# A change to a kernel

A Trainium2 kernel in raw Bass. Each change is traced through the code before it is run; then its result is given, and at the end why.

## The kernel

This version passes the check below. Parts that the changes do not touch are left out, as marked.

~~~python
from contextlib import ExitStack
import concourse.bass as bass
from concourse import mybir
F32 = mybir.dt.float32
I32 = mybir.dt.int32
ALU = mybir.AluOpType
ACT = mybir.ActivationFunctionType
AX = mybir.AxisListType
P = 128
D = 128
H = 4
C = D // H
T = 8
G = P * T
U = 4
UP = 10
R = 5
HC = C + 1
WC = H * HC + H
NA = 48
DW = D + H
PITCH = 144
# ... lines 23 to 26 left out
LAST = 2
REAL = 12500
SPAN = 2 * P
# ... lines 30 to 36 stand in the diff
    def __add__(self, n):
        return Group(self.j, self.c + n, self.u)
    def times(self, a, b=0):
        return a * self.c + b if self.j is None else self.j * (self.u * a) + (a * self.c + b)
    def use(self, a, b, ring=U):
        at = a * (self.c // ring) + b
        return at if self.j is None else self.j * (a * (self.u // ring)) + at
    def at_least(self, n):
        return self.j is not None or self.c >= n
def node_loop(eng, pairs, stages):
    def steps(j, numbers):
        for c in numbers:
            for stage, lag in stages:
                if j is not None or 0 <= c - lag < pairs:
                    stage(Group(j, c - lag, UP))
    steps(None, range(UP))
    with eng.Fori(0, pairs // UP - 1) as j:
# ... lines 54 to 71 stand in the diff
    def part(j, steps, last):
        held, used = [], 0
        for table, width, lag, limit in wants:
            lo, hi = max(steps[0] - lag, 0), min(last - lag, limit)
            n = max(hi - lo, 0) * width
            while len(pool) < used + n:
                pool.append(eng.alloc_register(f"{tag}_{len(pool)}"))
            regs, used = pool[used:used + n], used + n
            if n:
                eng.load(regs, table[0:1, bass.ds(lo * width if j is None else j * (U * width) + lo * width, n)])
            held.append((lo, width, regs))
        def near(k, g):
            lo, width, regs = held[k]
            return regs[(g.c - lo) * width:(g.c - lo + 1) * width]
        for c in steps:
            step(Group(j, c), near)
# ... lines 88 to 96 left out
def wait_alone(eng, waits, sem, value):
    eng.wait_ge(sem, value)
    eng.sem_inc(waits, 1)
class Chain:
    def __init__(self, eng, sem):
        self.eng, self.sem, self.base, self.n = eng, sem, 0, 0
    def at(self, base, n=0):
        self.base, self.n = base, n
    def mark(self, ins):
        self.n += 1
        ins.then_inc(self.sem, 1)
    def link(self, ins):
        self.mark(ins)
        self.eng.wait_ge(self.sem, self.base + self.n)
# ... lines 111 to 117 stand in the diff
    tiles_of_last = -(-last_edges // P)
    def tiles(g):
        return tiles_of_last if g.j is None and g.c == groups - 1 else T
    ctx = ExitStack()
    with ctx:
        def sb(name, shape, dt=F32):
            return ctx.enter_context(nc.sbuf_tensor(name, shape, dt))
        def pb(name, shape):
            return ctx.enter_context(nc.psum_tensor(name, shape, F32))
        xl_table = nc.dram_tensor("xl_table", (nodes, DW), F32, kind="Internal").ap()
# ... lines 128 to 131 left out
        rows = [sb(f"rows{s}", [P, T, PITCH]) for s in range(U)]
        ident = sb("ident", [P, P])
        iota_i = sb("iota_i", [P, P], I32)
        node_row = sb("node_row", [P, P])
        ids_i = sb("ids_i", [P, blocks], I32)
        node_id = sb("node_id", [P, blocks])
        w_lr = sb("w_lr", [P, 2 * D + H])
# ... lines 139 to 154 left out
        starts = sb("starts", [1, groups + EXTRA + 2], I32)
        spots = groups // U + LAST
        homes = sb("homes", [1, spots + 2], I32)
# ... lines 158 to 164 stand in the diff
        xr_more = sb("xr_more", [P, D])
        node_of = [sb(f"node_of{s}", [P, G]) for s in range(2)]
        edge_of = [sb(f"edge_of{s}", [P, T, P]) for s in range(2)]
        relu_h = [sb(f"relu_h{s}", [P, T, D]) for s in range(2)]
        prod = sb("prod", [P, T, D])
        wmsg = [sb(f"wmsg{s}", [P, T, WC]) for s in range(2)]
# ... lines 171 to 182 left out
        ph = [pb(f"ph{s}", [P, T, D]) for s in range(2)]
        pT1, pT2 = pb("pT1", [P, 512]), pb("pT2", [P, 512])
        pA = [pb(f"pA{s}", [P, 512]) for s in range(2)]
# ... lines 186 to 193 left out
        back = pT1[:, 3 * P:3 * P + 2 * H]
        weights = by_head(pT1[:, 2 * P:2 * P + H * T])
        near_row = pT2[:, T * NA:T * NA + P]
        pick = pA[1][0:1, 256:256 + WC]
        pens_across = pA[0][0:H, 256:256 + 2 * P]
        lr_bank = [t[:, :, :].rearrange("p t d -> p (t d)").rearrange("p (b k) -> p b k", b=2) for t in ph]
        firsts_bank = pA[0][:, 0:groups]
        pool_waits, pe_waits, v_waits, sp_waits, act_waits = (
            nc.alloc_semaphore(n) for n in ("pool_waits", "pe_waits", "v_waits", "sp_waits", "act_waits"))
        sems = {}
        def S(name):
            if name not in sems:
                sems[name] = nc.alloc_semaphore(name)
            return sems[name]
# ... lines 208 to 218 left out
        sums_blocks = sums_table[0:nodes, :].rearrange("(j q p b) k -> j p q b k", q=UP, b=2, p=P)
        def slots(t, width=D):
            flat = t[:, 0:G].bitcast(F32) if t in dst_row else \
# ... lines 222 to 227 stand in the diff
        ring_w = (slots(edge_of[0], DW) + slots(edge_of[1], DW))[0:R]
        ring_c = (slots(node_of[0]) + slots(node_of[1]))[0:R]
# ... lines 230 to 233 left out
        xr_pair, e_self_pair, sums_pair = split(xr[:, 0:blocks, :]), split(e_self), split(sums)
# ... lines 235 to 239 left out
        with nc.Block() as block:
            @block.sync
# ... lines 242 to 247 stand in the diff
                    s = q.c % (2 * R)
# ... lines 249 to 257 stand in the diff
                        sp.wait_ge(S("xr_ready"), q.times(1, 1))
                        sp.dma_start(xr_rows[:, bass.ds(q.times(1, 1 - R), R), :], xr_of[:, bass.ds(q.times(1, 1 - R), R), :])\
# ... lines 260 to 262 left out
            def _(pool):
                pool.memset(ident[:, :], 0.0).then_inc(S("ident0"), 1)
                pool.wait_ge(S("ident0"), 1)
                pool.affine_select(out=ident[:, :], in_=ident[:, :], compare_op=ALU.not_equal, fill=1.0,
                                   base=0, pattern=[[-1, P]], channel_multiplier=1).then_inc(S("ident_ready"), 1)
                pool.iota(iota_i[:, :], pattern=[[1, P]], base=0, channel_multiplier=0).then_inc(S("iota_ready"), 1)
# ... lines 269 to 286 left out
                link(pool.memset(att_heads[:, :], 0.0))
# ... lines 288 to 298 stand in the diff
                def across(q):
                    pe.wait_ge(S(f"x_in{q.c % (2 * R)}"), q.use(16, 16, 2 * R))
                    if q.at_least(2):
                        pe.wait_ge(S("xT_ready"), q.times(1, -1))
                    for b in range(2):
                        ins = pe.transpose((pT1, pT2)[q.c % 2][:, b * P:(b + 1) * P], ring_x[q.c % (2 * R)][:, b, :],
                                           ident[:, :])
                    ins.then_inc(S("x_taken"), 1)
                def product(q):
                    pe.wait_ge(S("xT_ready"), q.times(1, 1))
# ... lines 309 to 314 left out
                    for b in range(2):
                        ins = pe.matmul(lr_bank[q.c % 2][:, b, 0:DW + D], ring_a[q.c % R][:, b, :], w_lr[:, :],
# ... lines 317 to 323 left out
            def _(act):
# ... lines 325 to 329 left out
                ends = a["dst"][1:1 + groups * G].rearrange("(o g e) -> o g e", o=1, e=G)
# ... lines 331 to 336 left out
                for first in range(real, nodes, P):
                    n = min(P, nodes - first)
                    act.dma_start(x1_table[first:first + n, :], win[0:n, 0:D]).then_inc(S("pad_out"), 16)
                def copy_xT(q):
                    act.wait_ge(S("x_taken"), q.times(1, 1))
                    pT = (pT1, pT2)[q.c % 2]
                    act.activation(ring_a[q.c % R], pT[:, 0:2 * P].rearrange("p (b n) -> p b n", b=2), ACT.Copy)\
                       .then_inc(S("xT_ready"), 1)
                def copy_out(q):
                    s = q.c % R
# ... lines 347 to 353 stand in the diff
                node_loop(act, pairs, [(copy_xT, 0), (copy_out, 1)])
# ... lines 355 to 357 left out
            def _(v):
                done = 0
                def link(ins):
                    nonlocal done
                    done += 1
                    ins.then_inc(S("node_chain"), 1)
                    v.wait_ge(S("node_chain"), done)
# ... lines 365 to 385 left out
                def hidden_self(q):
# ... lines 387 to 390 left out
                    v.tensor_tensor(h_self, ring_w[q.c % R][:, :, 0:D], r, ALU.add).then_inc(S("self_added"), 1)
# ... lines 392 to 399 left out
                span_counts = spans[:, :].rearrange("o (g k) -> o g k", k=2)[:, :, 1]
# ... lines 401 to 407 stand in the diff
            if "xl" in tables:
                for s in range(R):
                    eng.wait_ge(S(f"xl_out{s}"), 16 * (pairs // R))
        SET = 1864
        room = sums[:, :, :].rearrange("p b k -> p (b k)")
        msets = room[:, 3 * groups * T:3 * groups * T + (1 + LAST) * SET].rearrange("p (f w) -> p f w", w=SET)
        at_x, at_xl, at_sums, at_pair, at_tmp, at_stat = 0, 256, 520, 792, 808, 816
        at_agg, at_self, at_norm, at_out = 840, 1096, 1352, 1608
        def piece(k, at, width=2 * D):
# ... lines 417 to 426 left out
        def at_rows(table, eng, start, width):
            at = eng.snap(start, min_val=0, max_val=nodes - SPAN)
            return bass.AP(table.tensor, at * width, [[2 * width, P], [1, 2 * width]])
        def load_rows(eng, start, k, landed):
            for at, table, width in ((at_x, a["x"], D), (at_xl, xl_table, DW), (at_pair + 2 * H, e_table, H)):
                eng.dma_start(piece(k, at, 2 * width), at_rows(table, eng, start, width)).then_inc(S(landed), 16)
        def stats_at(k0, k1):
            return msets[:, k0:k1, at_stat:at_stat + 24].rearrange("p f (b s) -> p f b s", b=2)
# ... lines 435 to 441 stand in the diff
        def left_over(eng, tag, body, left, size, span=None):
            n, n16 = eng.alloc_register(f"{tag}_n"), eng.alloc_register(f"{tag}_n16")
# ... lines 444 to 452 left out
        def add_up(pe, bank, parts):
            for k, part in enumerate(parts):
                ins = pe.matmul(bank, ident[:, :], part, start=(k == 0), stop=(k == len(parts) - 1))
# ... lines 456 to 466 left out
        def scaled(act, k, of, bank):
            st = piece(k, at_stat, 24).rearrange("p (b s) -> p b s", b=2)
            for b in range(2):
                ins = act.activation(in_two(of)[:, b, :], in_two(bank)[:, b, :], ACT.Identity,
# ... lines 471 to 478 left out
        def weights_in(v, k0, k1, link):
            su, pair = sums_of(k0, k1), pair_of_weights(k0, k1)
            n = k1 - k0
# ... lines 482 to 488 stand in the diff
        def weights_out(v, k0, k1, link):
            su, pair = sums_of(k0, k1), pair_of_weights(k0, k1)
            n = k1 - k0
            den = su[:, :, :, 0:H * HC].rearrange("p f b (h k) -> p f b h k", k=HC)[:, :, :, :, C]
            by_node = lambda t: t.rearrange("p f (b h) -> p f b h", b=2)
# ... lines 494 to 523 left out
        def refine(v, k0, k1, tag, n):
# ... lines 525 to 531 left out
            v.scalar_tensor_tensor(guess, square, 1.5, guess, ALU.add, ALU.mult).then_inc(S(f"{tag}_root"), 1)
# ... lines 533 to 536 left out
        def load_group(sp, g):
            s, n = g.c % U, tiles(g)
            sp.wait_ge(S("dst_taken0"), g.times(1, 1))
            sp.dma_start(dst_near[s][:, 0:n + 2], bass.AP(a["dst"].tensor, g.times(G), [[n, P], [1, n + 2]]))\
              .then_inc(S(f"near_in0{s}"), 16)
# ... lines 542 to 549 stand in the diff
            @block.sync
# ... lines 551 to 556 stand in the diff
                def step(g, near):
                    if g.j is None and g.c >= groups:
                        return
                    if merge_phase(g) == 3:
                        m = merge_of(g)
                        sp.load([home], homes[0:1, bass.ds(m.times(1), 1)])
                        wait_alone(sp, sp_waits, S("e_out"), 16)
                        wait_alone(sp, sp_waits, S("m_residual"), m.times(1, 1))
                        load_rows(sp, home, 0, "m_rows_in")
                    s = g.c % U
                    span = near(g)
                    if g.at_least(1):
                        sp.dma_start(xr_win[s][:, :], window(span[0])).then_inc(S(f"xr_in{s}"), 16)
                    else:
                        load_group(sp, g)
                        load_group(sp, g + 1)
                        sp.wait_ge(S("xr_out"), 16 * len(range(0, pairs, UP)))
                        sp.dma_start(xr_win[s][:, :], xr_table[0:P, :]).then_inc(S(f"xr_in{s}"), 16)
                        for q in range(R, pairs, UP):
                            sp.dma_start(xr_rows[:, q:q + R, :], xr_of[:, q:q + R, :]).then_inc(S("xr_out"), 16)
                        tables_stored(sp, ("xr", "xl"))
                    sp.reg_mov(base, span[0])
                    def further():
                        sp.reg_add(base, base, P)
                        sp.reg_add(n_more, n_more, 1)
                        wait_alone(sp, sp_waits, S("xr_more_used"), sp.snap(n_more, min_val=1, max_val=1 << 20))
                        sp.dma_start(xr_more[:, :], window(base)).then_inc(S("xr_more_in"), 16)
                    further_windows(sp, n, span, further)
                    if not g.at_least(1):
# ... lines 586 to 619 stand in the diff
                                                 ("pe_n", "pe_n_hide", "pe_n_in", "pe_n_sum", "pe_n_win"))
                for r in (n_hide, n_in, n_sum, n_win):
                    pe.reg_mov(r, 0)
                count = lambda r: pe.snap(r, min_val=1, max_val=1 << 20)
                pe.sem_inc(S("xr_more_used"), 1)
                pe.sem_inc(S("node_more_used"), 1)
# ... lines 626 to 637 stand in the diff
                    def product(xr_of, one_hot, stop):
                        by_tile = one_hot.rearrange("n (t p) -> n t p", t=T)
                        return [pe.matmul(h[:, k:min(k + 4, tiles(g)), :], xr_of[:, :], by_tile[:, k:min(k + 4, tiles(g)), :],
                                          start=False, stop=stop) for k in range(0, tiles(g), 4)]
                    def further():
                        pe.reg_add(n_hide, n_hide, 1)
                        pe.reg_add(n_in, n_in, 16)
                        wait_alone(pe, pe_waits, S("node_more_made"), count(n_hide))
                        pe.wait_ge(S("xr_more_in"), count(n_in))
                        product(xr_more, node_more, False)[-1].then_inc(S("xr_more_used"), 1)
                        wait_alone(pe, pe_waits, S("xr_more_used"), count(n_hide) + 1)
# ... lines 649 to 667 left out
                def sum_up(g, span):
# ... lines 669 to 684 left out
                    ins = visit(0)
                    if not (g.j is None and g.c + 2 >= groups):
                        ins = turn_pens(g + 2)
                    ins.then_inc(S("summed"), 1)
                def pick_last(g):
                    wait_alone(pe, pe_waits, S("win_ready"), count(n_win))
# ... lines 691 to 694 left out
                    pe.wait_ge(S("m_agg"), m.times(1, 1))
                    combine(pe, k).then_inc(S("m_added"), 1)
# ... lines 697 to 704 stand in the diff
                        pe.matmul(ph[0][:, 0, :], ident[:, :], ident[:, :], start=True, stop=True)
                def step(g, near):
                    more = not (g.j is None and g.c >= groups)
                    beyond = not (g.j is None and g.c + 1 >= groups)
                    if not g.at_least(1):
                        turn_pens(g).then_inc(S("first_turned"), 1)
                        sources(g)
                        targets(g, near(g))
                        attend(g)
                    if beyond:
                        sources(g + 1)
                    if more:
                        pe.wait_ge(S("run_ready"), g.times(1, 1))
                        run_h = by_head(run, tiles(g))
                        pe.transpose(pT1[0:H, 0:P], run_h[:, :, tiles(g) - 1], ident[:, :])
                        pe.transpose(pT1[0:H, P:2 * P], run_h[:, :, 0], ident[:, :]).then_inc(S("ends_across"), 1)
# ... lines 721 to 724 left out
                    if more:
                        wait_alone(pe, pe_waits, S("carry_ready"), g.times(1, 1))
# ... lines 727 to 892 left out
            def _(v):
# ... lines 894 to 897 left out
                count = lambda r: v.snap(r, min_val=1, max_val=1 << 20)
# ... lines 899 to 908 stand in the diff
                    v.memset(limits, -float(real))
# ... lines 910 to 918 left out
                    v.sem_inc(S("homes_made"), 1)
# ... lines 920 to 938 left out
                def further_one_hots(g, span):
                    s = g.c % U
                    first, to = first_node[:, s:s + 1], tiles(g) * P
                    ids = dst_row[s][:, 1:1 + to].rearrange("n (p t) -> n p t", t=tiles(g))
                    def further():
# ... lines 944 to 946 left out
                        v.tensor_scalar(first, first, float(P), None, ALU.add).then_inc(S("more_chain"), 1)
                        v.wait_ge(S("more_chain"), count(n_hide))
                        v.tensor_scalar(in_tiles(node_more, tiles(g)), ids, first, None, ALU.is_equal).then_inc(S("node_more_made"), 1)
# ... lines 950 to 955 left out
                def prepare(g):
# ... lines 957 to 964 stand in the diff
                     .then_inc(S("pens_made"), 1)
                def maxima(g):
# ... lines 967 to 973 stand in the diff
                                                   ALU.add, ALU.max))
# ... lines 975 to 984 stand in the diff
                    if g.at_least(1):
# ... lines 986 to 1000 left out
                def edge_one_hot(g, span):
# ... lines 1002 to 1005 left out
                    one_hot = lambda k: v.tensor_tensor(edge_of[k][:, 0:n_of, :], dst_rel[:, 0:n_of].unsqueeze(2).to_broadcast([P, n_of, P]),
# ... lines 1007 to 1017 left out
                def shift(g):
# ... lines 1019 to 1032 left out
                     .then_inc(S("shifted_ready"), 1)
                    wait_alone(v, v_waits, S("shifted_ready"), g.times(1, 1))
# ... lines 1035 to 1046 stand in the diff
                        weighted(v, k).then_inc(S("m_agg"), 1)
                def merge_stats(m, k, tag):
# ... lines 1049 to 1053 left out
                def merge_root(m, k0, k1, tag):
                    refine(v, k0, k1, tag, m.times(1, 1)).then_inc(S(f"{tag}_offset"), 1)
# ... lines 1056 to 1059 left out
                def clear_neighbours(m):
                    n = (blocks + 1) * P - m.c * clear if m.j is None else clear
                    v.tensor_copy(neigh_t[:, bass.ds(m.times(clear), min(n, clear))], zero[:, :].to_broadcast([P, min(n, clear)]))
                def step(g, near):
# ... lines 1064 to 1074 stand in the diff
                    if not (g.j is None and g.c + 1 >= groups):
                        further_one_hots(g + 1, near(g + 1))
                    if g.at_least(1):
                        carry(last)
                    if more:
                        across(g)
                    if not (g.j is None and g.c + 2 >= groups):
                        first_of(g + 2)
                    if g.at_least(1):
                        edge_one_hot(last, near(last))
                    if not (g.j is None and g.c + 1 >= groups):
                        prepare(g + 1)
                    if more:
                        shift(g)
                    phase, m = merge_phase(g), merge_of(g)
                    if phase == 1:
                        merge_in(m, 0, 1)
                    if phase == 2:
                        merge_stats(m, 0, "m_a")
                    if phase == 3:
                        merge_gamma(m, 0)
                        clear_neighbours(m)
                    if phase == 4:
                        merge_stats(m, 0, "m_b")
                    if more:
                        weigh(g)
                    if phase == 1:
                        merge_weigh(m, 0, 1)
                    if phase == 2:
                        merge_root(m, 0, 1, "m_a")
                    if phase == 4:
                        merge_root(m, 0, 1, "m_b")
# ... lines 1107 to 1202 left out
                    def link(ins):
                        links[0] += 1
                        ins.then_inc(S(f"rest_link{links[0]}"), 1)
                        wait_alone(v, v_waits, S(f"rest_link{links[0]}"), n())
# ... lines 1207 to 1240 left out
        last = groups - 1
# ... lines 1242 to 1249 left out
        def out_rows(eng, start):
            at = eng.snap(start, min_val=0, max_val=nodes - P)
            return bass.AP(out.tensor, at * D, [[D, P], [1, D]])
        with nc.Block() as block:
            @block.sync
            def _(sp):
# ... lines 1256 to 1260 left out
                def rows_of(start):
                    at = sp.snap(start, min_val=0, max_val=nodes - P)
                    return bass.AP(x1_table.tensor, at * D, [[D, P], [1, D]])
                def load(g):
# ... lines 1265 to 1271 stand in the diff
                        sp.dma_start(attr[s][p:p + parts, 0:w, :].rearrange("p t d -> p (t d)"), src).then_inc(S(f"attr_in{s}"), 16)
# ... lines 1273 to 1275 left out
                def step(g, near):
                    if in_range(g, groups):
                        load(g)
                    if in_range(g + -2, windows):
                        load_window(g + -2, near(0, g + -2)[0])
# ... lines 1281 to 1293 left out
            def _(pool):
# ... lines 1295 to 1301 stand in the diff
                        wait_alone(pool, pool_waits, S(f"src_in1{s}"), j * 16 + 16)
                        gather(s, T)
                for s in range(U):
                    wait_alone(pool, pool_waits, S(f"src_in1{s}"), 16 * (groups // U))
                    gather(s, tiles(Group(None, groups - U + s)))
            @block.tensor
            def _(pe):
                n, n_sum = pe.alloc_register("pe1_n"), pe.alloc_register("pe1_n_sum")
                pe.reg_mov(n_sum, 0)
                pe.sem_inc(S("neigh_summed"), U)
                def visit(bank, s, one_hot, n, parts=(0, 1)):
                    for k in parts:
                        m = rows[s][:, :, 0:D] if k else attr[s]
                        for t in range(n):
                            ins = pe.matmul(bank, m[:, t, :], one_hot[:, t, :], start=(k == 0 and t == 0),
# ... lines 1317 to 1368 left out
                def step(g, near):
                    if g.j is None and g.c == last - 1:
                        sum_attr(g)
                        across(g)
                        up(g + -1)
                        down(g + -2)
                        sum_rows(g, near(0, g))
                        down(g + -1)
                    elif g.j is None and g.c == last:
                        across(g)
                        sum_attr(g)
                        up(g + -1)
                        sum_rows(g, near(0, g))
                    else:
                        for stage, lag in ((across, 0), (up, 1), (down, 2)):
                            if in_range(g + -lag, windows):
                                stage(g + -lag)
                        if in_range(g, groups):
                            sum_group(g, near(0, g))
# ... lines 1388 to 1426 left out
                def step(g, near):
                    root_first = tail_place(g + -1) == 0
                    if root_first:
                        take_root(g + -1)
                    if in_range(g, windows):
                        add_b1(g)
                    if in_range(g + -1, windows):
                        if not root_first:
                            take_root(g + -1)
                        finish(g + -1, near(0, g + -1)[0])
# ... lines 1437 to 1520 left out
                def step(g, near):
                    past = g.c - last if g.j is None else -1
                    if in_range(g, groups):
                        mark(g)
                    if past == 2:
                        return
                    if in_range(g + -2, windows):
                        leaky(g + -2)
                    if past <= 0 and in_range(g + -3, windows):
                        stats(g + -3)
                        invert(g + -3)
                    if in_range(g + -LAG, groups):
                        add(g + -LAG, near(1, g + -LAG))
                    if in_range(g + -1, windows):
                        h_in(g + -1, near(2, g + -1)[0])
                    if past == 0:
                        stats(g + -2)
                    if in_range(g, groups):
                        mark_further(g, near(0, g))
                    if past == 0:
                        invert(g + -2)
                    if past == 1:
                        leaky(g + -1)
                        for k in (g + -2, g + -1):
                            stats(k)
                            invert(k)
# ... lines 1547 to 1569 left out
    src, dst = np.asarray(inputs["src"]), np.asarray(inputs["dst"])
    n, edges = x.shape[0], src.shape[0]
    blocks = -(-(n + 1) // (2 * UP * P)) * 2 * UP
    groups = -(-edges // (U * G)) * U
# ... lines 1574 to 1593 left out
~~~

## The check

Each version is built for the chip and then run in the instruction-level simulator with its race detector on. The run must end, and the outputs must be finite and agree with the reference within bounds. A version can fail by a data race, a semaphore race, a deadlock, NaN or inf, wrong values, a read of memory that it has not written, or a refusal by the build. The simulator fills memory that was never written with NaN and refuses most reads of bytes that still belong to an earlier tile.

## Change 1, to the kernel above

~~~diff
--- before.py
+++ after.py
@@ -30,7 +30,7 @@
 LAG = 1
 BACK = 3
 TAIL = 3
-AHEAD = 3
+RING = 2 * U
 class Group:
     def __init__(self, j, c, u=U):
         self.j, self.c, self.u = j, c, u
@@ -54,18 +54,22 @@
         steps(j, range(UP, 2 * UP))
     steps(None, range(pairs, pairs + max(lag for _, lag in stages)))
 def sweep(eng, groups, step, ends=None, layer=0, back=1):
-    def part(tag, j, first, steps, lo, n):
+    pool = []
+    def part(j, first, steps, lo, n):
         regs = []
         if ends is not None:
-            regs = [eng.alloc_register(f"ends{layer}_{tag}_{k}") for k in range(2 * n)]
-            eng.load(regs, ends[0:1, bass.ds(2 * first if j is None else j * (2 * U), 2 * n)])
+            while len(pool) < 2 * n:
+                pool.append(eng.alloc_register(f"ends{layer}_{len(pool)}"))
+            regs = pool[0:2 * n]
+            eng.load(regs, ends[0:1, bass.ds(2 * first if j is None else j * (2 * RING), 2 * n)])
         for c in steps:
-            step(Group(j, c), lambda g: (regs[2 * (g.c - lo)], regs[2 * (g.c - lo) + 1]))
-    part("head", None, 0, range(back), 0, max(2, back))
-    with eng.Fori(0, groups // U - 1) as j:
-        part("body", j, 0, range(back, U + back), 0, U + max(2, back))
-    base = groups - U
-    part("tail", None, base, range(base + back, groups + back), base, U)
+            step(Group(j, c, RING), lambda g: (regs[2 * (g.c - lo)], regs[2 * (g.c - lo) + 1]))
+    loops = (groups - back - (RING - 1)) // RING
+    done = RING * loops
+    part(None, 0, range(back), 0, max(2, back))
+    with eng.Fori(0, loops) as j:
+        part(j, 0, range(back, RING + back), 0, RING + max(2, back))
+    part(None, done, range(done + back, groups + back), done, groups - done)
 def walk(eng, tag, groups, step, back, extra=0, wants=(), unrolled=0):
     loops = (groups - back) // U - unrolled
     pool = []
@@ -111,7 +115,7 @@
 def build(nc, a, out, edges, groups, blocks):
     nodes, real = blocks * P, REAL
     pairs = blocks // 2
-    assert groups % U == 0 and groups > U and pairs % UP == 0 and pairs > UP
+    assert groups % U == 0 and groups > 2 * RING and (groups - U) % RING == 0 and pairs % UP == 0 and pairs > UP
     assert nodes - 2 * UP * P <= real <= nodes - SPAN
     assert edges % T == 0 and 0 < groups * G - edges < G
     last_edges = edges - (groups - 1) * G
@@ -158,7 +162,7 @@
         xr = sb("xr", [P, blocks + 1, D])
         sums = sb("sums", [P, blocks, WC])
         e_self = sb("e_self", [P, blocks, H])
-        src_idx = [sb(f"src_idx{s}", [P, T], I32) for s in range(U)]
+        src_idx = [sb(f"src_idx{s}", [P, T], I32) for s in range(RING)]
         dst_near = [sb(f"dst_near{s}", [P, T + 2], I32) for s in range(U)]
         dst_row = [sb(f"dst_row{s}", [P, G + T], I32) for s in range(U)]
         xr_win = [sb(f"xr_win{s}", [P, D]) for s in range(U)]
@@ -222,6 +226,13 @@
                 t[:, :, :].rearrange("p t d -> p (t d)") if len(t.shape) == 3 else t[:, :]
             return [flat[:, k:k + 2 * width].rearrange("p (b d) -> p b d", b=2)
                     for k in range(0, G - 2 * width + 1, 2 * width)]
+        assert U * PITCH <= 3 * groups
+        pre_rows = sums[:, :, :].rearrange("p b k -> p (b k)")[:, 0:U * T * PITCH].rearrange("p (s t k) -> p s t k", s=U, t=T)
+        rows_of_slot = [t[:, :, :] for t in rows] + [pre_rows[:, s] for s in range(U)]
+        pre_pairs = [(g, t) for g in range(U) for t in range(0, T, 2)]
+        pre_x = [relu_h[1][:, t:t + 2, :] for t in range(0, T, 2)]
+        def row_slot(g):
+            return (g.c + U) % RING
         row_slots = slots(rows[0]) + slots(rows[1]) + slots(rows[2]) + slots(rows[3])
         ring_x, ring_a = row_slots[0:2 * R], row_slots[2 * R:3 * R]
         ring_b = (slots(edge_of[0]) + slots(edge_of[1]))[0:R]
@@ -242,6 +253,11 @@
             def _(sp):
                 for t, n in ((w_lr[:, 0:D], "W_l"), (w_lr[:, DW:DW + D], "W_r")):
                     sp.dma_start(t, a[n]).then_inc(S("products_in"), 16)
+                def load_numbers(k):
+                    sp.dma_start(src_idx[k][:, :], bass.AP(a["src"].tensor, k * G, [[T, P], [1, T]]))\
+                      .then_inc(S(f"src_in0{k}"), 16)
+                for k in range(U):
+                    load_numbers(k)
                 def load(q):
                     if q.at_least(2 * R):
                         sp.wait_ge(S("x_taken"), q.times(1, 1 - 2 * R))
@@ -249,9 +265,8 @@
                     sp.dma_start(ring_x[s], x_pair[q.times(1)]).then_inc(S(f"x_in{s}"), 16)
                 def store(q):
                     s = q.c % R
-                    if q.j is None and q.c < AHEAD:
-                        sp.dma_start(src_idx[q.c][:, :], bass.AP(a["src"].tensor, q.c * G, [[T, P], [1, T]]))\
-                          .then_inc(S(f"src_in0{q.c}"), 16)
+                    if q.j is None and q.c < U:
+                        load_numbers(U + q.c)
                     sp.wait_ge(S("xl_ready"), q.times(1, 1))
                     sp.dma_start(xl_pair[q.times(1)], ring_w[s]).then_inc(S(f"xl_out{s}"), 16)
                     if s == R - 1 and q.c % UP < R:
@@ -288,11 +303,12 @@
                 for h in range(H):
                     link(pool.tensor_copy(att_heads[C * h:C * (h + 1), h:h + 1], att_col[C * h:C * (h + 1), :]))
                 pool.sem_inc(S("consts_made"), 1)
-                def add_linear(q):
-                    pool.wait_ge(S("self_summed"), q.times(1, 1))
-                    e_of = e_self_pair[:, q.times(1)]
-                    pool.tensor_tensor(e_of, e_of, ring_w[q.c % R][:, :, D:DW], ALU.add).then_inc(S("e_made"), 1)
-                node_loop(pool, pairs, [(add_linear, 0)])
+                for k in range(U):
+                    pool.wait_ge(S(f"src_in0{k}"), 16)
+                    for t in range(T):
+                        pool.indirect_dma_start(pre_rows[:, k, t, 0:D], None, a["x"][:, :],
+                                                bass.IndirectOffsetOnAxis(ap=src_idx[k][:, t:t + 1], axis=0))\
+                            .then_inc(S(f"gathered0{U + k}"), 16)
             @block.tensor
             def _(pe):
                 pe.wait_ge(S("ident_ready"), 1)
@@ -347,7 +363,7 @@
                     act.wait_ge(S("lr_ready"), q.times(1, 1))
                     if q.at_least(R):
                         act.wait_ge(S(f"xl_out{s}"), q.use(16, 0, R))
-                        act.wait_ge(S("e_made"), q.times(1, 1 - R))
+                        act.wait_ge(S("self_added"), q.times(1, 1 - R))
                     act.activation(ring_w[s], lr_bank[q.c % 2][:, :, 0:DW], ACT.Copy).then_inc(S("xl_ready"), 1)
                     act.activation(xr_pair[:, q.times(1)], lr_bank[q.c % 2][:, :, DW:DW + D], ACT.Copy)\
                        .then_inc(S("xr_ready"), 1)
@@ -401,7 +417,6 @@
                 v.tensor_scalar(span_counts, span_counts, 7, None, ALU.arith_shift_right)
                 v.wait_ge(S("first_spread"), 1)
                 v.tensor_copy(firsts[:, :], firsts_bank)
-                v.wait_ge(S("e_made"), pairs)
         def tables_stored(eng, tables):
             if "xr" in tables:
                 eng.wait_ge(S("xr_out"), 16 * (pairs // R))
@@ -435,7 +450,7 @@
         def merge_phase(g):
             return 0 if not g.at_least(1) else (g.c - 1) % U + 1
         def merge_of(g):
-            return Group(g.j, (g.c - 1) // U, 1)
+            return Group(g.j, (g.c - 1) // U, RING // U)
         act_last = []
         neigh_t = xr[:, :, :].rearrange("p b d -> p (b d)")
         clear = -(-((blocks + 1) * P) // (groups // U))
@@ -482,7 +497,9 @@
             den = su[:, :, :, 0:H * HC].rearrange("p f b (h k) -> p f b h k", k=HC)[:, :, :, :, C]
             by_node = lambda t: t.rearrange("p f (b h) -> p f b h", b=2)
             tmp, own, self_ = msets[:, k0:k1, at_tmp:at_tmp + 2 * H], pair[:, :, 0, :], pair[:, :, 1, :]
+            linear = msets[:, k0:k1, at_xl:at_xl + 2 * DW].rearrange("p f (b d) -> p f b d", b=2)[:, :, :, D:DW]
             link(v.tensor_scalar(by_node(tmp), den, 0.0, -BIG, ALU.is_le, ALU.mult))
+            link(v.tensor_tensor(by_node(self_), by_node(self_), linear, ALU.add))
             link(v.tensor_tensor(by_node(own), su[:, :, :, H * HC:WC], by_node(tmp), ALU.add))
             link(v.tensor_tensor(tmp, own, self_, ALU.max))
             return v.tensor_tensor(pair, pair, tmp.unsqueeze(2).to_broadcast([P, n, 2, 2 * H]), ALU.subtract)
@@ -542,8 +559,7 @@
             sp.dma_start(dst_row[s][:, 0:n * P + 2], bass.AP(a["dst"].tensor, g.times(G), [[0, P], [1, n * P + 2]]))\
               .then_inc(S(f"row_in0{s}"), 16)
         def load_sources(sp, g):
-            s, n = g.c % U, tiles(g)
-            sp.wait_ge(S("src_taken0"), g.times(1, 2))
+            s, n = g.c % RING, tiles(g)
             sp.dma_start(src_idx[s][:, 0:n], bass.AP(a["src"].tensor, g.times(G), [[n, P], [1, n]]))\
               .then_inc(S(f"src_in0{s}"), 16)
         with nc.Block() as block:
@@ -551,6 +567,8 @@
             def _(sp):
                 base, n, n_more, home = (sp.alloc_register(r) for r in ("sp_base", "sp_n", "sp_n_more", "sp_home"))
                 sp.reg_mov(n_more, 0)
+                for k in range(U):
+                    sp.wait_ge(S(f"gathered0{U + k}"), 16 * T)
                 def window(first):
                     rows_at = sp.snap(first, min_val=0, max_val=nodes - 1)
                     return bass.AP(xr_table.tensor, rows_at * D, [[D, P], [1, D]])
@@ -586,34 +604,33 @@
                         sp.wait_ge(S("homes_made"), 1)
                     elif not (g.j is None and g.c + 1 >= groups):
                         load_group(sp, g + 1)
-                    if g.at_least(1) and not (g.j is None and g.c + AHEAD - 1 >= groups):
-                        load_sources(sp, g + (AHEAD - 1))
+                    if g.at_least(1) and not (g.j is None and g.c + RING - 1 >= groups):
+                        load_sources(sp, g + (RING - 1))
                 sweep(sp, groups, step, spans)
                 last_homes = [sp.alloc_register(f"sp_home{k}") for k in range(LAST)]
                 sp.load(last_homes, homes[0:1, spots - LAST:spots])
                 for k in range(LAST):
                     load_rows(sp, last_homes[k], 1 + k, "last_rows_in")
                 for s in range(BACK):
-                    sp.wait_ge(S(f"rows_free0{s}"), groups // U + 1)
-                    sp.dma_start(src_idx[s][:, :], bass.AP(a["src"].tensor, s * G, [[T, P], [1, T]]))\
+                    sp.wait_ge(S(f"rows_free0{s}"), (groups - U) // RING + 1)
+                    sp.dma_start(src_idx[U + s][:, :], bass.AP(a["src"].tensor, s * G, [[T, P], [1, T]]))\
                       .then_inc(S(f"src_in1{s}"), 16)
             @block.gpsimd
             def _(pool):
                 tables_stored(pool, ("xl",))
-                def gather(s, n):
-                    for t in range(n):
-                        pool.indirect_dma_start(rows[s][:, t, 0:DW], None, xl_table[:, :],
-                                                bass.IndirectOffsetOnAxis(ap=src_idx[s][:, t:t + 1], axis=0))\
+                def gather(g):
+                    k, s = g.c % RING, row_slot(g)
+                    wait_alone(pool, pool_waits, S(f"src_in0{k}"), g.use(16, 16, RING))
+                    wait_alone(pool, pool_waits, S(f"rows_free0{s}"), (g + U).use(1, 0, RING))
+                    for t in range(tiles(g)):
+                        pool.indirect_dma_start(rows_of_slot[s][:, t, 0:DW], None, xl_table[:, :],
+                                                bass.IndirectOffsetOnAxis(ap=src_idx[k][:, t:t + 1], axis=0))\
                             .then_inc(S(f"gathered0{s}"), 16)
-                with pool.Fori(0, groups // U - 1) as j:
-                    for s in range(U):
-                        wait_alone(pool, pool_waits, S(f"src_in0{s}"), j * 16 + 16)
-                        wait_alone(pool, pool_waits, S(f"rows_free0{s}"), j + 1)
-                        gather(s, T)
-                for s in range(U):
-                    wait_alone(pool, pool_waits, S(f"src_in0{s}"), 16 * (groups // U))
-                    wait_alone(pool, pool_waits, S(f"rows_free0{s}"), groups // U)
-                    gather(s, tiles(Group(None, groups - U + s)))
+                with pool.Fori(0, (groups - U) // RING - 1) as j:
+                    for c in range(U, U + RING):
+                        gather(Group(j, c, RING))
+                for c in range(groups - RING, groups):
+                    gather(Group(None, c, RING))
             @block.tensor
             def _(pe):
                 n, n_hide, n_in, n_sum, n_win = (pe.alloc_register(r) for r in
@@ -626,12 +643,12 @@
                 pe.sem_inc(S("edge_more_used"), 1)
                 pe.sem_inc(S("m_residual"), 1)
                 def sources(g):
-                    s, h = g.c % U, ph[0]
-                    wait_alone(pe, pe_waits, S(f"gathered0{s}"), g.use(16 * T, 16 * tiles(g)))
+                    s, h = row_slot(g), ph[0]
+                    wait_alone(pe, pe_waits, S(f"gathered0{s}"), (g + U).use(16 * T, 16 * tiles(g) - (16 * T if s < U else 0), RING))
                     if g.at_least(1):
                         pe.wait_ge(S("relu_ready"), g.times(2, 0))
                     for t in range(tiles(g)):
-                        pe.matmul(h[:, t, :], rows[s][:, t, 0:D], ident[:, :], start=(t % 4 == 0), stop=False,
+                        pe.matmul(h[:, t, :], rows_of_slot[s][:, t, 0:D], ident[:, :], start=(t % 4 == 0), stop=False,
                                   is_transpose=True)
                 def targets(g, span):
                     s, h = g.c % U, ph[0]
@@ -697,8 +714,29 @@
                 def merge_residual(m, k):
                     pe.wait_ge(S("m_gamma"), m.times(1, 1))
                     residual(pe, k).then_inc(S("m_residual"), 1)
-                for _ in range(24):
-                    pe.matmul(pA[0][:, 0:P], ident[:, :], ident[:, :], start=True, stop=True)
+                def turn_pre(k):
+                    g, t = pre_pairs[k]
+                    if t == 0:
+                        pe.wait_ge(S(f"gathered0{U + g}"), 16 * T)
+                    if k >= 2:
+                        pe.wait_ge(S("xT_ready"), pairs + k - 1)
+                    for b in range(2):
+                        ins = pe.transpose((pT1, pT2)[k % 2][:, b * P:(b + 1) * P], pre_rows[:, g, t + b, 0:D], ident[:, :])
+                    ins.then_inc(S("x_taken"), 1)
+                def multiply_pre(k):
+                    pe.wait_ge(S("xT_ready"), pairs + k + 1)
+                    if k >= 2:
+                        pe.wait_ge(S("xl_ready"), pairs + k - 1)
+                    for b in range(2):
+                        ins = pe.matmul(lr_bank[k % 2][:, b, 0:DW], pre_x[k % len(pre_x)][:, b, :], w_lr[:, 0:DW],
+                                        start=True, stop=True)
+                    ins.then_inc(S("lr_ready"), 1)
+                for k in range(len(pre_pairs) + 1):
+                    if k < len(pre_pairs):
+                        turn_pre(k)
+                    if k >= 1:
+                        multiply_pre(k - 1)
+                pe.wait_ge(S("xl_ready"), pairs + len(pre_pairs))
                 pe.matmul(pA[1][:, 256:512], ident[:, :], w_lr[:, 0:256], start=True, stop=True)
                 def keep_going(n):
                     for _ in range(n):
@@ -899,10 +937,17 @@
                 for s in range(U):
                     v.sem_inc(S(f"rows_free0{s}"), 1)
                 v.sem_inc(S("dst_taken0"), U)
-                v.sem_inc(S("src_taken0"), U)
                 soft = Chain(v, S("soft_chain"))
-                v.tensor_copy(near_row, node_row[:, :]).then_inc(S("near_row_made"), 1)
-                v.wait_ge(S("near_row_made"), 1)
+                def convert(first, last):
+                    for k in range(first, last):
+                        if k < len(pre_pairs):
+                            v.wait_ge(S("x_taken"), pairs + k + 1)
+                            v.tensor_copy(pre_x[k % len(pre_x)], (pT1, pT2)[k % 2][:, 0:2 * P].rearrange("p (b n) -> p b n", b=2))\
+                             .then_inc(S("xT_ready"), 1)
+                        if k >= 1:
+                            g, t = pre_pairs[k - 1]
+                            v.wait_ge(S("lr_ready"), pairs + k)
+                            v.tensor_copy(pre_rows[:, g, t:t + 2, 0:DW], lr_bank[(k - 1) % 2][:, :, 0:DW]).then_inc(S("xl_ready"), 1)
                 link = Chain(v, S("head_chain")).link
                 def homes_of_merges():
                     passed, limits, step_on = (prod[:, :, :].rearrange("p t d -> p (t d)")[0:1, k:k + spots] for k in (768, 832, 896))
@@ -957,8 +1002,7 @@
                     big, n = dst_big[g.c % 2], tiles(g)
                     v.wait_ge(S("big_made"), g.times(1, 1))
                     v.tensor_tensor(by_head(pens_of(g), n)[:, :, 1:n], big[:, 1:n].unsqueeze(1).to_broadcast([P, H, n - 1]),
-                                    big[:, 2:n + 1].unsqueeze(1).to_broadcast([P, H, n - 1]), ALU.subtract)\
-                     .then_inc(S("src_taken0"), 1)
+                                    big[:, 2:n + 1].unsqueeze(1).to_broadcast([P, H, n - 1]), ALU.subtract)
                     v.tensor_scalar(pen_first[g.c % 2][:, 0:n], big[:, 1:n + 1], big[:, 0:1], -1.0, ALU.subtract, ALU.mult)
                     v.tensor_scalar(pen_last[g.c % 2][:, 0:n], big[:, 1:n + 1], big[:, n + 1:n + 2], None, ALU.subtract)
                     v.tensor_tensor(is_last[g.c % 2][:, 0:n], big[:, 1:n + 1], big[:, 2:n + 2], ALU.not_equal)\
@@ -967,7 +1011,7 @@
                     soft.at(g.times(SOFT_LINKS))
                     v.wait_ge(S("products_ready"), g.times(1, 1))
                     pens, n = pens_of(g), tiles(g)
-                    linear = rows[g.c % U][:, 0:n, D:DW].rearrange("p t h -> p h t")
+                    linear = rows_of_slot[row_slot(g)][:, 0:n, D:DW].rearrange("p t h -> p h t")
                     v.tensor_tensor(by_head(logit, n), by_head(products, n), linear, ALU.add).then_inc(S("logits_made"), 1)
                     v.wait_ge(S("logits_made"), g.times(1, 1))
                     soft.link(v.tensor_tensor_scan(fwd[:, 0:H * n], pens[:, 0:H * n], logit[:, 0:H * n], -BIG,
@@ -975,10 +1019,10 @@
                     v.tensor_tensor_scan(run[:, 0:H * n][:, ::-1], pens[:, :0:-1], fwd[:, 0:H * n][:, ::-1], -BIG,
                                          ALU.add, ALU.max).then_inc(S("run_ready"), 1)
                 def weigh(g):
-                    s, w, n = g.c % U, wmsg[g.c % 2], tiles(g)
+                    s, w, n = row_slot(g), wmsg[g.c % 2], tiles(g)
                     heads = w[:, 0:n, 0:H * HC].rearrange("p t (h k) -> p t h k", k=HC)
                     v.wait_ge(S("weights_ready"), g.times(1, 1))
-                    v.tensor_tensor(heads[:, :, :, 0:C], rows[s][:, 0:n, 0:D].rearrange("p t (h c) -> p t h c", h=H),
+                    v.tensor_tensor(heads[:, :, :, 0:C], rows_of_slot[s][:, 0:n, 0:D].rearrange("p t (h c) -> p t h c", h=H),
                                     weights[:, :, 0:n].rearrange("p h t -> p t h").unsqueeze(3).to_broadcast([P, n, H, C]), ALU.mult)\
                      .then_inc(S(f"rows_free0{s}"), 1)
                 def carry(g):
@@ -1035,12 +1079,12 @@
                     assert soft.n == SOFT_LINKS
                 merging = Chain(v, S("merge_chain"))
                 def merge_in(m, k0, k1):
-                    merging.at(m.times(7))
+                    merging.at(m.times(8))
                     wait_alone(v, v_waits, S("m_rows_in"), m.times(48, 48))
                     v.wait_ge(S("m_sums_in"), m.times(16, 16 * (k1 - k0)))
                     weights_in(v, k0, k1, merging.link).then_inc(S("m_exp_in"), 1)
                 def merge_weigh(m, k0, k1):
-                    merging.at(m.times(7), 3)
+                    merging.at(m.times(8), 4)
                     v.wait_ge(S("m_exp"), m.times(1, 1))
                     weights_out(v, k0, k1, merging.link)
                     for k in range(k0, k1):
@@ -1064,11 +1108,17 @@
                     last = g + -1
                     more = not (g.j is None and g.c >= groups)
                     if not g.at_least(1):
+                        half = len(pre_pairs) // 2
+                        convert(0, half + 1)
                         prepare(g)
                         first_of(g)
+                        convert(half + 1, half + 5)
                         homes_of_merges()
                         first_of(g + 1)
+                        convert(half + 5, 2 * half + 1)
                         starts_of_steps()
+                        v.tensor_copy(near_row, node_row[:, :]).then_inc(S("near_row_made"), 1)
+                        v.wait_ge(S("near_row_made"), 1)
                         further_one_hots(g, near(g))
                     if more:
                         maxima(g)
@@ -1265,7 +1315,7 @@
                     s, n = g.c % U, tiles(g)
                     sp.wait_ge(S("neigh_summed"), g.times(1, 1))
                     if g.at_least(BACK):
-                        sp.dma_start(src_idx[s][:, 0:n], bass.AP(a["src"].tensor, g.times(G), [[n, P], [1, n]]))\
+                        sp.dma_start(src_idx[U + s][:, 0:n], bass.AP(a["src"].tensor, g.times(G), [[n, P], [1, n]]))\
                           .then_inc(S(f"src_in1{s}"), 16)
                     for p, parts, w in [(0, P, T)] if n == T else shares_of_last:
                         src = bass.AP(a["edge_attr"].tensor, g.times(G * D, p * n * D), [[n * D, parts], [1, w * D]])
@@ -1295,7 +1345,7 @@
                 def gather(s, n):
                     for t in range(n):
                         pool.indirect_dma_start(rows[s][:, t, 0:D], None, x1_table[:, :],
-                                                bass.IndirectOffsetOnAxis(ap=src_idx[s][:, t:t + 1], axis=0))\
+                                                bass.IndirectOffsetOnAxis(ap=src_idx[U + s][:, t:t + 1], axis=0))\
                             .then_inc(S(f"gathered1{s}"), 16)
                 with pool.Fori(0, groups // U - 1) as j:
                     for s in range(U):
~~~

### Trace

1. The hunks in order.
- `AHEAD` becomes `RING` = 8.
- `sweep` uses one register pool and unrolls by 8.
- The asserts change.
- `src_idx` gets 8 slots.
- `pre_rows` is a view in `sums`, and `rows_of_slot`, `pre_x` and `row_slot` are new.
- Block 1 sync loads src numbers 0 to 7.
- Block 1 gpsimd drops `add_linear` and gathers raw x for groups 0 to 3.
- `copy_out` waits on `self_added`, and the `e_made` waits go.
- `merge_of` uses unit 2.
- `weights_in` gains one add and link.
- `load_sources` loses its `src_taken0` wait.
- sync waits for `gathered04` to `gathered07`.
- The gathers, `sources`, `maxima` and `weigh` use 8 row slots.
- PE gets `turn_pre` and `multiply_pre`; V gets `convert`.
- `near_row` is made later, and the merge chain goes from 7 to 8.
- Layer 1 uses `src_idx[U + s]`.

2. Sweep. `groups` depends on an input not printed, but the assert makes it 4 modulo 8; take 196. Then `loops` = (196 - 1 - 7)//8 = 23 and `done` = 184. The head runs step 0. The body runs c = 1..8 with j = 0..22, so steps 1..184. The tail runs 185..196. The body loads 10 groups, and c = 8 with g + 1 asks for entry 9, which is held. The tail loads 12 groups, 24 registers. The old head, body and tail took 4 + 12 + 8 = 24, so the number allocated does not grow.

3. Merge numbers. `Group(g.j, (g.c - 1) // U, RING // U)`: c = 1..4 gives 0 and c = 5..8 gives 1, plus 2j. In the tail, 185 gives 46 and 196 gives 48, so 49 merges without a gap. `use` with the default ring multiplies j by 8//4 = 2, as the four-slot buffers need.

4. Gather waits. Group 4: row slot 0, src slot 4, `src_in04` >= 16, `rows_free00` >= 8//8 = 1, met by the initial increment. Group 8: slot 4, `src_in00` >= 32 (block 1 load, then step 1 load), `rows_free04` >= 12//8 = 1, met by `weigh(0)`. Group 12: `rows_free00` >= 2. The loop covers 4..187 and the tail 188..195. No slot is refilled before `weigh` releases it.

5. PE counts in `sources`. Group 0: slot 4, 0 + 128 = 128, from the block 1 gather. Group 4: 128 + 128 - 128 = 128. Group 8: 256. Group 195: slot 7, 24·128 plus its own tiles, with 24 full earlier uses (3..187). All agree.

6. Does removing `src_taken0` expose `src_idx`? At step g, sync writes the slot of g + 7, which `gather(g-1)` reads. `load_group(sp, g + 1)` comes just before it and waits `dst_taken0` >= g + 2. With the initial 4, that needs g - 2 takings, so groups 0..g-3. If group g-3 is released in `edge_one_hot(last)`, V is in step g-2, after `across(g-2)`. PE issued `ends_across` for g-2 only after `sources(g-1)` had waited for gather g-1. That would order the overwrite. The `dst_taken0` increment is in left-out lines, so this closes only conditionally. Slots 0 to 3 are covered separately by sync's opening waits at 16 * T = 128.

7. End and layer 1. `rows_free0{s}` >= 24 + 1 = 25. Slot 0 serves groups 4, 12, ..., 188, which is 24, plus the initial one. That shows gather 188, the last reader of `src_idx[4]`, is finished. The same holds for slots 5 and 6. Layer 1's sync and gpsimd lines both use `U + s`, and the `src_in1` counts are unchanged.

8. `pre_rows`: 4·8·144 = 4608 words of `sums`. `msets` starts at 3·196·8 = 4704, and the assert covers this. Gathers write columns 0:128 from `a["x"]`, and `convert` writes 0:132. PE reads them as rows only after `xl_ready` >= pairs + 16, and V's later reads follow through `products_ready`. Other uses of the low part of `sums` during layer 0 are in left-out lines.

9. The pre pipeline has 16 pairs. PE at k = 0: turn 0. At k = 1: turn 1, multiply 0 after `xT_ready` >= 51. At k = 2: turn 2 needs 51, since conversion 0 must have read pT1. V at k = 1 waits `x_taken` 52, copies, waits `lr_ready` 51, then writes rows 0. Multiply 2 waits `xl_ready` >= 51 before reusing `ph[0]`. At k = 16 V only drains, and the calls `convert(0, 9)`, `(9, 13)` and `(13, 17)` cover 0..16 once. `pre_x` has four slots, and slot k%4 is rewritten after V has seen multiply k-2. While V reads one pT or ph tensor, PE writes the other, so the banks are separate. Each product is 132 columns in one bank. fp32 transpose and copies into SBUF are legal.

10. Could the interleaving deadlock? Between the `convert` calls V runs `prepare(0)`, `first_of` and `homes_of_merges`. `prepare` waits on `big_made`. PE publishes `first_turned` only after the pre loop, and V's printed start does not wait on it. No cycle appears in the printed lines.

11. `near_row` is `pT2[:, 384:512]`, the bank of odd `turn_pre` outputs. V now writes it after `convert(half + 5, 2 * half + 1)`, so all transposes are behind it. Could PE's first `attend` touch pT2 before the copy? PE is released by V's last `xl_ready`, while `starts_of_steps` and the copy follow. The region below 384 is T * NA wide, and where `attend` writes is left out, as is where ScalarE makes the node one-hots that `targets(0)` needs. The Trainium skill's PSUM page warns that two engines on one bank and quadrant collide even at disjoint columns. This stays an open risk, not a shown fault.

12. The linear term. `add_linear` once added columns D:DW of the projected rows to `e_self`. Now `linear` takes the same columns from `msets` at `at_xl`, whose 264 words hold two rows of 132, after `m_rows_in`. Shapes are [P, f, 2, 4] on both sides. The add is linked before `tmp` takes the max. `weights_in` has 4 links instead of 3, matching `merging.at(m.times(8), 4)` and the step of 8. Values are preserved.

13. `ring_w` reuse: `self_added` is attached to the V instruction that reads 0:D, and `xl_out` covers the DMA reader. With the pool reader gone, no reader of D:DW is left except that DMA. Both `e_made` waits are removed along with their producer, so nothing waits forever.

14. Semaphore waits: `gathered04` could rise past 128 only through gather 8, which needs `src_in00` >= 32, issued by sync after its opening waits. That order holds for slots 5 to 7 too. SBUF growth is 128 bytes per partition.

15. Forecast. All printed counts, slots and the split of the linear term agree. The riskiest new access is the unguarded `src_idx` load, which the `dst_taken0` wait in `load_group` closes if released where step 6 places it. Next is the `near_row` copy against the first `attend`, a possible bank race. With no failure shown, a pass is the likelier outcome.

Verdict before the run: it passes the check (chance of passing: 70 in 100).

### Result

The version failed with a data race.

~~~text
PsumBankConflict: PSUM bank conflict (core 0): PE WRITE(pT2) and the earlier DVE WRITE(pT2) both use PSUM bank 5, partitions 0-31, and nothing orders them: the earlier instruction is DVE instruction #225 and engine PE is only synchronized with DVE instructions through #215.
Prior Instruction I-6931 : DVE TensorCopy wait:S[head_chain]>=13 out=[dt.float32@pT2_set+384:[[512, 128], [1, 128]]] in=[dt.float32@node_row_set:[[128, 128], [1, 128]]]  update:S[near_row_made]++1
Current Instruction I-2763 :  PE Matmult wait:S[relu_ready]>=1 out=[dt.float32@pT2_set:[[512, 128], [8, 48]]] in=[dt.float32@att_heads_set:[[48, 128], [1, 48]], dt.float32@relu_h0_set:[[1024, 128], [1, 128]]] start_tensor_calc=True stop_tensor_calc=False tile_size=(128, 128) tile_position=(0, 0) 
~~~

## Trying a fix

Step 11 named this open risk: DVE #225 is the moved `near_row` copy at `pT2_set+384`, PE's matmul is the first `attend`, and DVE #215, PE's latest synchronized point, precedes that copy. PE needs `near_row_made` >= 1 before that first use.

~~~diff
--- before.py
+++ after.py
@@ -749,4 +749,5 @@
                         sources(g)
                         targets(g, near(g))
+                        wait_alone(pe, pe_waits, S("near_row_made"), 1)
                         attend(g)
                     if beyond:
~~~

The wait orders every write of the first `attend` after the copy, and later PE work follows in queue order. The failed run had already issued the copy before this matmul, so V does not need `attend` to reach it, and no cycle should arise. The semaphore gets one unconditional increment, and no memory is added. What remains is a later fault the stop could have hidden, such as the `src_idx` reload or the merge chain. Chance of passing: 77 in 100.

The patched version deadlocked.

~~~text
DeadlockException: Deadlock detected!
simulate(): machine quiescent with 7 timeline(s) still parked — deadlock:
  Core 0: DVE waits for PE, PE waits for PL, PL waits for SP, SP waits for DVE.
  The program has branches, so an instruction said to be still to come may never run.
  Core 0: DVE is stuck at I-7805 (TensorCopy, kernel.py:1040): ends_across (Sem203) is 6 and must be >= 7. PE I-2873 (Matmult, kernel.py:759) adds 1 on each pass of its loop, and PE is stuck in that loop at I-3483; 18 more instructions would add to it.
  Core 0: PE is stuck at I-3483 (EventSemaphore, just before kernel.py:651): gathered03 (Sem187) is 0 and must be >= 128. PL I-2245 (DMACopy, kernel.py:626) would add 16, but comes 3 instructions after I-2240, where PL is stuck; 15 more instructions would add to it.
[cut]
~~~

### A second try, on top of the first

The `pT2` conflict no longer shows; another fault does. The message is cut. PE lacks `gathered03` >= 128: row slot 3 is group 7, needed by `sources(7)` in step 6, where DVE wants `ends_across` >= 7. PL waits for SP; `rows_free03` >= 1 was met initially, so PL lacks `src_in07` >= 16. Only `store` with `q.j is None` and `q.c` = 3 loads number 7. That stage lags in left-out lines; likely its unlooped head ends at `q.c` = 2, which `AHEAD` = 3 fitted, so `q.c < U` skipped number 7. Step 1 loads group 8, and `src_in07` next rises in step 8, behind DVE. A repair must load eight numbers within five opening loads and three `store` turns.

~~~diff
--- before.py
+++ after.py
@@ -257,5 +257,5 @@
                     sp.dma_start(src_idx[k][:, :], bass.AP(a["src"].tensor, k * G, [[T, P], [1, T]]))\
                       .then_inc(S(f"src_in0{k}"), 16)
-                for k in range(U):
+                for k in range(U + 1):
                     load_numbers(k)
                 def load(q):
@@ -266,6 +266,6 @@
                 def store(q):
                     s = q.c % R
-                    if q.j is None and q.c < U:
-                        load_numbers(U + q.c)
+                    if q.j is None and q.c < U - 1:
+                        load_numbers(U + 1 + q.c)
                     sp.wait_ge(S("xl_ready"), q.times(1, 1))
                     sp.dma_start(xl_pair[q.times(1)], ring_w[s]).then_inc(S(f"xl_out{s}"), 16)
~~~

Numbers 0 to 4 load at the opening and 5 to 7 at `q.c` 0 to 2, the turns the kernel used before, so each `src_in0` semaphore gets 16 once and group 7 can be gathered. Group 15 still waits for 32. No slot is written twice and no memory is added. The run reached step 6 without a race, which favours the steady loop; the tail and the handover of `src_idx` to layer 1 remain untested. Chance of passing: 76 in 100.

The patched version passed the check.

The runs confirm both faults and the pass of the patched version, which was not run on a chip. The patch cures: one wait precedes the first `attend`, and number 7 gets its load. Neither `load_numbers` hunk was tested alone, and the lag of `store` is a guess at left-out lines. "must load eight numbers within five opening loads and three `store` turns" is too strict: eight opening loads also cover every number. Number 4 now loads earlier.

## Why change 1 failed

Two engines may not touch one PSUM bank and quadrant unordered, whatever the columns: the message and the Trainium skill's PSUM page give that rule. In the passing kernel the copy and its wait came before `prepare(0)` and all that V posted from there on, so a wait of PE on any of those posts ahead of the first `attend` also ordered the copy. Which wait that was stands in left-out lines.

That page reports PSUM_COLLISION and mostly dropped VectorE writes when such accesses overlap, so on a chip `near_row` could be left with wrong values; whether the two accesses overlap there was not run.

The second rule: a wait needs a producer that is issued without depending on that wait, and code under `q.j is None` in a looped stage is emitted only for the indices that the unrolled head or tail reaches for that stage; for `q.c < U` only the head counts. `steps` passes `c - lag`, so a head of `UP` steps gives a lagged stage fewer than `UP` turns. Before the change `AHEAD` = 3 limited both the block 1 loads and the first later load, `load_sources(sp, g + (AHEAD - 1))`, so the two met without a gap.

The trace in hindsight. Step 11 found the exact pair, named the same-bank rule, and then ended with "This stays an open risk, not a shown fault"; step 15 turned that into "With no failure shown, a pass is the likelier outcome". The printed code weighed against this: the diff moves the copy behind the last `xl_ready`, the only printed wait on `near_row_made` in the failing version is V's own, and `near_row` starts at `T * NA`, which leaves 384 columns of the same bank for another use. Setting the old position beside the new one shows that V's posts from `prepare(0)` to the last `xl_ready` no longer come after the copy; whether PE waited for a later post before `attend` stood in left-out lines, and the message shows that it did not. Step 15 also ranked the risks wrongly: it called the `src_idx` load the riskiest new access and put the `near_row` copy second.

Step 1's "Block 1 sync loads src numbers 0 to 7" took `q.c < U` at its word; the deadlock shows that number 7 had no load. Step 4 checked groups 4, 8 and 12, but not the last number that block 1 has to supply, group 7, and the lag that decides it stands in left-out lines.

Step 9's "the banks are separate" holds for the pre pipeline but stops before `attend`. The recounts in steps 2, 3, 5, 7 and 12 stand. Step 6 left the `src_idx` overwrite conditional; the patched version keeps those lines, and the check raised nothing there.

To carry over. When a PSUM write moves later on its engine, list the other engines' accesses to that bank and quadrant, at any column, and require an order for each: either the access waits on a signal carried by the write itself or by a later compute instruction of its engine, or posted behind a wait or an explicit drain that covers the write, or the write waits for the access. When a preload grows, check that its last index is really emitted, with the stage's lag counted.
